# A change to a kernel

A Trainium2 kernel in raw Bass. Each change is traced through the code before it is run; then its result is given, and at the end why.

## The inputs

From the reference program:

~~~python
kernel_name = 'mk_xattn_ffn_d1_seqx_r4_23f5b4'
~~~

The reference program's inputs, by name, type and shape:

~~~text
x: float32 [4, 512, 512]
itok_BxS_13_99985: int32 [4, 512]
ctx_2048: float32 [4, 512, 512]
L0_ffn_w_gate: float32 [2048, 512]
L0_ffn_w_up: float32 [2048, 512]
L0_ffn_w_down: float32 [512, 2048]
L0_ffn_ln_weight: float32 [2048]
~~~

## The kernel

This version passes the check below. Parts that the changes do not touch are left out, as marked.

~~~python
from contextlib import ExitStack
import concourse.bass as bass
from concourse import mybir
ALU = mybir.AluOpType
ACT = mybir.ActivationFunctionType
AXX = mybir.AxisListType.X
F32 = mybir.dt.float32
F16 = mybir.dt.float16
BF16 = mybir.dt.bfloat16
I32 = mybir.dt.int32
ABSMAX = bass.bass_isa.ReduceOp.absmax
SUM = bass.bass_isa.ReduceOp.add
P = 128
ROUNDER = 1.5 * 2.0**23
LN_EPS = 1e-5
RMS_EPS = 1e-6
QUANT_EPS = 1e-5
QMAX = 127.0
VOCAB = 25000
XN_SCALE = 2.0**10
def routed_experts_then_quantised_ffn(
    nc: bass.Bass,
# ... lines 23 to 30 left out
):
    T, D = x.shape
    E = experts.shape[0]
    F = w_gate.shape[0]
    KC = D // P
    NT = T // P
    NX = E - 1
    NS = NX + NT
    CPP = T // P
    NC = F // D
    FK = F // P
    PER_EXPERT = VOCAB // E
    CE = 2 * KC * D
    WCH = 2048
    WN = D * F // P // WCH
    assert (T, D, E, F) == (2048, 512, 4, 2048) and experts.shape[1] == D and WN == 4
    ctx = ExitStack()
    with ctx:
        def sb(name, shape, dt):
            return ctx.enter_context(nc.sbuf_tensor(name, shape, dt))
        def sem(name):
            return ctx.enter_context(nc.semaphore(name))
        X1 = sb("X1", [P, NT * D], F32)
        CT = sb("CT", [P, E * CE], F16)
        WT = sb("WT", [P, 3 * D * F // P], BF16)
        STAGE = sb("STAGE", [P, 2 * WN * WCH], F32)
        xn = sb("xn", [P, D], F32)
        xhl = [sb(f"xhl{i}", [P, 2 * D], F16) for i in range(2)]
# ... lines 59 to 63 left out
        w_tern = sb("w_tern", [P, WCH], BF16)
# ... lines 65 to 70 left out
        C_SCALE, Z_SCALE, H_SCALE, Y_SCALE, IR, IB, RR, BB = (sc[:, i:i + 1] for i in range(8))
# ... lines 72 to 79 left out
        wmean = sb("wmean", [P, 3], F32)
        wscale = sb("wscale", [P, 3], F32)
        wq127 = sb("wq127", [P, 3], F32)
        up0, down0 = F * D // P, 2 * F * D // P
# ... lines 84 to 88 left out
        def start(cols, dt=F32):
            n = cols if dt in (F32, I32) else (cols + 1) // 2
            a = Wf[:, at[0]:at[0] + n]
            at[0] += n
            assert at[0] <= up0 // 2
            return a if dt == F32 else a.bitcast(dt)
        ident = start(P)
        ltri = start(P, BF16)
        ones = start(P, BF16)
        iota_i = start(P, I32)
        iota_p = start(P)
        iota_h = iota_p[:, 0:NT]
        tpos_i = start(CPP, I32)
        tpos = start(CPP)
        row_i = start(NT, I32)
        row = start(NT)
        tile0_i = start(NT + 1, I32)
        tile0 = start(NT + 1)
        tok = start(CPP, I32)
        PAD = CPP // 2
        ge = start(NX * CPP, BF16).rearrange("p (b c) -> p b c", b=NX)
# ... lines 110 to 116 left out
        rank = start(CPP)
        rank_i = start(CPP, I32)
        hi_i = start(CPP, I32)
        lo_i = start(CPP, I32)
        lo_hot = start(CPP * P, F16).rearrange("p (c l) -> p c l", c=CPP)
        hi_f = start(CPP * NT).rearrange("p (c h) -> p c h", c=CPP)
# ... lines 123 to 131 left out
        xsum = start(NX * 2)
        S1 = STAGE[:, WN * WCH:]
        lnw = S1[:, 0:F]
        h = S1[:, F:2 * F]
        q1x = S1[:, 2 * F:2 * F + D]
        xc = S1[:, 2 * F + D:2 * F + 2 * D]
        x_rest = S1[:, 2 * F + 2 * D:].bitcast(BF16)
        qx = [x_rest[:, i * D:(i + 1) * D] for i in range(2)]
        qxT = [x_rest[:, (2 + i) * D:(3 + i) * D].rearrange("p (k t) -> p k t", k=KC) for i in range(2)]
        S0 = STAGE[:, 0:WN * WCH]
        hw = [S0[:, i * F:(i + 1) * F] for i in range(2)]
        q1h = S0[:, 2 * F:3 * F]
# ... lines 144 to 149 left out
        g_b = [g_a[:, :], h_a[:, :]]
        oidx = sb("oidx", [P, 2], I32)
        stb = sb("stb", [P, 2, 6], F32)
        mvb = sb("mvb", [P, 2, 2], F32)
        sx = sb("sx", [P, 2, 10], F32)
        sh = sb("sh", [P, 2, 13], F32)
        psum = ctx.enter_context(nc.psum_tensor("psum", [P, 8 * 512], F32))
# ... lines 157 to 162 left out
        NB = len(ct_ps)
        tok_in = sem("tok_in")
        ctx_in = [sem(f"ctx_in{e}") for e in range(E)]
        x_in = [sem(f"x_in{s}") for s in range(NS)]
        w_in = [sem(f"w_in{c}") for c in range(3 * WN)]
        lnw_in = sem("lnw_in")
        consts = sem("consts")
        consts_f = sem("consts_f")
# ... lines 171 to 180 left out
        scale_ok = sem("scale_ok")
        ct_ps_ok = sem("ct_ps_ok")
        ct_hi = sem("ct_hi")
        ct_lo = sem("ct_lo")
# ... lines 185 to 188 left out
        xn_ok = sem("xn_ok")
        xh_ok = sem("xh_ok")
        xl_ok = sem("xl_ok")
        xT_ok = [sem(f"xT_ok{i}") for i in range(2)]
        z_ok = sem("z_ok")
        g_ok = sem("g_ok")
        h_ok = sem("h_ok")
        hh_ok = sem("hh_ok")
        hl_ok = sem("hl_ok")
        hT_ok = [sem(f"hT_ok{i}") for i in range(2)]
        y_ok = sem("y_ok")
        added = sem("added")
        merged = sem("merged")
        w_abs = sem("w_abs")
        w_tot = sem("w_tot")
        w_mul = sem("w_mul")
        w_mean = sem("w_mean")
        w_r1 = sem("w_r1")
        w_r2 = sem("w_r2")
        w_q = sem("w_q")
        wT_ok = sem("wT_ok")
        b_bn = sem("b_bn")
        b_mv = sem("b_mv")
        b_ve = sem("b_ve")
        b_r = sem("b_r")
        b_neg = sem("b_neg")
        b_xc = sem("b_xc")
        b_max = sem("b_max")
        b_inv = sem("b_inv")
        b_f = sem("b_f")
        b_a = sem("b_a")
        b_gu = sem("b_gu")
        b_q1 = sem("b_q1")
        b_q = sem("b_q")
# ... lines 223 to 242 left out
        res_ok = sem("res_ok")
        oidx_ok = sem("oidx_ok")
        out_ok = [sem(f"out_ok{i}") for i in range(2)]
        stood_apart = sem("stood_apart")
        block = ctx.enter_context(nc.Block())
        def w_chunk(c):
            a = (c % (2 * WN)) * WCH
            return STAGE[:, a:a + WCH]
        def w_dram(c):
            w, j = divmod(c, WN)
            if w < 2:
                return (w_gate, w_up)[w][j * D:(j + 1) * D, :].rearrange("(c p) h -> p c h", p=P)
            return w_down[j * P:(j + 1) * P, :]
        def x_rows(s):
            return x_extra[s] if s < NX else X1[:, (s - NX) * D:(s - NX + 1) * D]
        ABS = {3 + c: c for c in range(3 * WN)}
        QUANT = {7 + c: c for c in range(3 * WN)}
        EXPERT_ORDER = [1, 2, 3, 0]
        def live(u):
            return not isinstance(u, int) or 0 <= u < NT
        def past(u, n):
            return not isinstance(u, int) or u >= n
        def col(t, c, n=1):
            return t[:, c:c + n]
        def apart(eng, u):
            if not isinstance(u, int):
                eng.sem_inc(stood_apart, 1)
        @block.sync
        def _(sp):
            sp.dma_start(tok, token_ids.rearrange("(p c) -> p c", p=P)).then_inc(tok_in, 16)
            for e in EXPERT_ORDER:
                sp.dma_start(S1[:, e * KC * D:(e + 1) * KC * D].rearrange("p (j d) -> p j d", j=KC),
                             experts[e].rearrange("(j p) d -> p j d", p=P)).then_inc(ctx_in[e], 16)
            for c in range(WN):
                sp.dma_start(w_chunk(c).rearrange("p (c h) -> p c h", c=WCH // D), w_dram(c)).then_inc(w_in[c], 16)
            def slot_xT(s):
                sp.wait_ge(xh_ok, s + 1)
                sp.wait_ge(xl_ok, s + 1)
                if s >= 2:
                    sp.wait_ge(z_ok, s - 1)
                sp.dma_start_transpose(out=xT[s % 2][:, :, :], in_=xhl[s % 2][:, :]).then_inc(xT_ok[s % 2], 16)
            def slot_hT(s):
                sp.wait_ge(hh_ok, s + 1)
                sp.wait_ge(hl_ok, s + 1)
                if s >= 2:
                    sp.wait_ge(y_ok, s - 1)
                sp.dma_start_transpose(out=hT[s % 2][:, :, :], in_=hhl[s % 2][:, :]).then_inc(hT_ok[s % 2], 16)
            def weights_T(c):
                sp.wait_ge(w_q, c + 1)
                if c == 3 * WN - 2:
                    sp.wait_ge(merged, NX)
                sp.dma_start_transpose(
                    out=WT[:, c * WCH:(c + 1) * WCH].rearrange("p (b t) -> p b t", b=WCH // P),
                    in_=w_tern[:, :]).then_inc(wT_ok, 16)
            def tile_qxT(u, par):
                sp.wait_ge(b_q, u + 1)
                apart(sp, u)
                if past(u, 2):
                    sp.wait_ge(gu_ok, NC * (u - 1))
                    apart(sp, u)
                sp.dma_start_transpose(out=qxT[par], in_=qx[par]).then_inc(b_qT[par], 16)
            def tile_qT(u, par):
                sp.wait_ge(q_ok, u + 1)
                apart(sp, u)
                if past(u, 2):
                    sp.wait_ge(d_ok, u - 1)
                    apart(sp, u)
                else:
                    sp.wait_ge(y_ok, NS)
                sp.dma_start_transpose(out=qT[par], in_=qh).then_inc(qT_ok[par], 16)
            slot_xT(0)
            slot_xT(1)
            for t in range(NS + 1):
                if t < NS:
                    slot_hT(t)
                if t + 2 < NS:
                    slot_xT(t + 2)
                if t - 1 in QUANT:
                    weights_T(QUANT[t - 1])
            tile_qxT(0, 0)
            tile_qxT(1, 1)
            def step(u, par):
                if live(u + 2):
                    tile_qxT(u + 2, par)
                if live(u - 1):
                    tile_qT(u - 1, 1 - par)
            for u in range(2):
                step(u, u % 2)
            with sp.Fori(2, NT - 3, 2) as u:
                step(u, 0)
                step(u + 1, 1)
            for u in range(NT - 2, NT + 1):
                step(u, u % 2)
            for i in range(2):
                sp.wait_ge(out_ok[i], 16 * NT // 2)
        @block.gpsimd
        def _(pool):
            nc.gpsimd.memset(half_neg[:, :], -0.5).then_inc(consts, 1)
            nc.gpsimd.iota(tpos_i, [[1, CPP]], base=0, channel_multiplier=CPP).then_inc(consts, 1)
            nc.gpsimd.iota(iota_i, [[1, P]], base=0, channel_multiplier=0).then_inc(consts, 1)
            nc.gpsimd.iota(row_i, [[P, NT]], base=0, channel_multiplier=1).then_inc(consts, 1)
            nc.gpsimd.iota(tile0_i, [[P, NT + 1]], base=0, channel_multiplier=0).then_inc(consts, 1)
            nc.gpsimd.memset(ones, 1.0).then_inc(consts, 1)
            nc.gpsimd.memset(ltri, 1.0).then_inc(consts, 1)
            nc.gpsimd.memset(ident, 0.0).then_inc(consts, 1)
            pool.wait_ge(consts, 8)
            nc.gpsimd.affine_select(out=ltri, in_=ltri, compare_op=ALU.is_gt, fill=0.0, base=0,
                                    pattern=[[1, P]], channel_multiplier=-1).then_inc(consts, 1)
            nc.gpsimd.affine_select(out=ident, in_=ident, compare_op=ALU.not_equal, fill=1.0, base=0,
                                    pattern=[[-1, P]], channel_multiplier=1).then_inc(consts, 1)
            def gather(s):
                nc.gpsimd.indirect_dma_start(x_rows(s), None, x,
                                             bass.IndirectOffsetOnAxis(ap=idx[:, s:s + 1], axis=0)
                                             ).then_inc(x_in[s], 16)
            def slot_r(s):
                pool.wait_ge(ln_ve, s + 1)
                if s >= 4:
                    pool.wait_ge(xn_ok, s - 3)
                nc.gpsimd.tensor_tensor(col(rx, s % 4), col(ve, s % 4), half_neg[:, :], ALU.pow).then_inc(ln_r, 1)
            pool.wait_ge(idx_ok, 1)
            gather(0)
            gather(1)
            gather(2)
            pool.wait_ge(nsq_ok, E)
            nc.gpsimd.partition_all_reduce(nsq[:, 4:8], nsq[:, 0:4], P, ABSMAX).then_inc(nmax_ok, 1)
            gather(3)
            slot_r(0)
            gather(4)
            slot_r(1)
            gather(5)
            slot_r(2)
            gathered = [6]
            for t in range(NS + 1):
                if t + 3 < NS:
                    slot_r(t + 3)
                for _ in range(2):
                    if gathered[0] < NS:
                        gather(gathered[0])
                        gathered[0] += 1
                if t - 1 in QUANT:
                    c = QUANT[t - 1]
                    pool.wait_ge(w_r2, c + 1)
                    if c:
                        pool.wait_ge(wT_ok, 16 * c)
                    nc.gpsimd.tensor_scalar(w_tern[:, :], w_chunk(c), 1.0, -ROUNDER, ALU.mult, ALU.add).then_inc(w_q, 1)
                if t in QUANT:
                    c = QUANT[t]
                    w = c // WN
                    pool.wait_ge(w_mean, w + 1)
                    nc.gpsimd.tensor_scalar(w_chunk(c), w_chunk(c), col(wscale, w), ROUNDER,
                                            ALU.mult, ALU.add).then_inc(w_r1, 1)
                if t + 1 in QUANT and QUANT[t + 1] % WN == 0:
                    c = QUANT[t + 1]
                    pool.wait_ge(w_abs, c + WN)
                    nc.gpsimd.partition_all_reduce(wtot[:, c:c + WN], wsum[:, c:c + WN], P, SUM).then_inc(w_tot, 1)
            def x_scalars(u, par):
                pool.wait_ge(b_ve, u + 1)
                nc.gpsimd.tensor_tensor(sx[:, par, 1:2], sx[:, par, 0:1], half_neg[:, :], ALU.pow).then_inc(b_r, 1)
                pool.wait_ge(b_r, 2 * u + 1)
                apart(pool, u)
                nc.gpsimd.tensor_scalar(sx[:, par, 2:3], sx[:, par, 1:2], QMAX / QUANT_EPS, 0.0,
                                        ALU.mult, ALU.add).then_inc(b_r, 1)
            def x_steps(u, par):
                pool.wait_ge(b_max, u + 1)
                if past(u, 2):
                    pool.wait_ge(hb_ok, NC * (u - 1))
                apart(pool, u)
                nc.gpsimd.tensor_scalar(sx[:, par, 3:4], sx[:, par, 4:5], sx[:, par, 1:2], QUANT_EPS,
                                        ALU.mult, ALU.max).then_inc(b_a, 1)
                pool.wait_ge(b_a, u + 1)
                apart(pool, u)
                nc.gpsimd.tensor_scalar(sx[:, par, 6:8], wq127[:, 0:2], sx[:, par, 3:4], None,
                                        ALU.mult).then_inc(b_gu, 1)
            def weigh(u, par, c):
                pool.wait_ge(hb_ok, NC * u + c + 1)
                if past(u, 2):
                    pool.wait_ge(q1_ok, u - 1)
                nc.gpsimd.tensor_tensor(hw[par][:, c * D:(c + 1) * D], h[:, c * D:(c + 1) * D],
                                        lnw[:, c * D:(c + 1) * D], ALU.mult).then_inc(hw_ok, 1)
            def h_scalars(u, par):
                s = sh[:, par, :]
                pool.wait_ge(sq_ok, 2 * (u + 1))
                apart(pool, u)
                nc.gpsimd.tensor_scalar(s[:, 2:3], s[:, 0:1], s[:, 1:2], F * RMS_EPS, ALU.add, ALU.add).then_inc(p_v, 1)
                pool.wait_ge(p_v, u + 1)
                nc.gpsimd.tensor_tensor(s[:, 3:4], s[:, 2:3], half_neg[:, :], ALU.pow).then_inc(p_r, 1)
                pool.wait_ge(p_r, u + 1)
                apart(pool, u)
                nc.gpsimd.tensor_scalar(s[:, 4:5], s[:, 3:4], float(F) ** 0.5 * QMAX / QUANT_EPS, 0.0,
                                        ALU.mult, ALU.add).then_inc(p_rk, 1)
            def h_steps(u, par):
                s = sh[:, par, :]
                pool.wait_ge(v_m, u + 1)
                apart(pool, u)
                nc.gpsimd.tensor_scalar(s[:, 9:10], s[:, 7:8], s[:, 3:4], float(F) ** 0.5, ALU.mult, ALU.mult).then_inc(p_a, 1)
                pool.wait_ge(p_a, 2 * u + 1)
                apart(pool, u)
                nc.gpsimd.tensor_scalar(s[:, 10:11], s[:, 9:10], QUANT_EPS, 0.0, ALU.max, ALU.add).then_inc(p_a, 1)
                pool.wait_ge(p_a, 2 * u + 2)
                if past(u, 2):
                    pool.wait_ge(res_ok, u - 1)
                apart(pool, u)
                nc.gpsimd.tensor_scalar(s[:, 11:12], s[:, 10:11], wq127[:, 2:3], None, ALU.mult).then_inc(p_d, 1)
            def scatter(u, par):
                if past(u, 2):
                    pool.wait_ge(out_ok[par], (u - par) * 8)
                nc.gpsimd.tensor_copy(oidx[:, par:par + 1], idx[:, bass.ds(u + NX, 1)]).then_inc(oidx_ok, 1)
                pool.wait_ge(oidx_ok, u + 1)
                pool.wait_ge(res_ok, u + 1)
                apart(pool, u)
                nc.gpsimd.indirect_dma_start(out, bass.IndirectOffsetOnAxis(ap=oidx[:, par:par + 1], axis=0),
                                             res[par], None).then_inc(out_ok[par], 16)
            for u in range(2):
                x_scalars(u, u)
                x_steps(u, u)
            pool.wait_ge(lnw_in, 16)
            pool.wait_ge(w_q, 3 * WN)
            def step(u, par):
                if live(u):
                    weigh(u, par, 0)
                if live(u - 1):
                    h_steps(u - 1, 1 - par)
                if live(u):
                    weigh(u, par, 1)
                if live(u + 2):
                    x_scalars(u + 2, par)
                if live(u):
                    weigh(u, par, 2)
                if live(u + 2):
                    x_steps(u + 2, par)
                if live(u - 3):
                    scatter(u - 3, 1 - par)
                if live(u):
                    weigh(u, par, 3)
                    h_scalars(u, par)
# ... lines 478 to 485 left out
        def _(act):
            for n, e in enumerate(EXPERT_ORDER):
                act.wait_ge(ctx_in[e], 16)
                if n:
                    act.wait_ge(nsq_ok, n)
                nc.scalar.activation(CTf[:, 0:KC * D], S1[:, e * KC * D:(e + 1) * KC * D], ACT.Square,
                                     accum_out=col(nsq, e)).then_inc(nsq_ok, 1)
            act.wait_ge(scale_ok, 1)
            act.wait_ge(nsq_ok, E)
            def slot_xh(s):
                act.wait_ge(xn_ok, s + 1)
                if s >= 2:
                    act.wait_ge(xT_ok[s % 2], 16 * (s // 2))
                nc.scalar.activation(xhl[s % 2][:, 0:D], xn[:, :], ACT.Copy).then_inc(xh_ok, 1)
            for g in range(E * KC):
                e, k = EXPERT_ORDER[g // KC], g % KC
                act.wait_ge(ct_ps_ok, g + 1)
                a = e * CE + k * D
                nc.scalar.activation(CT[:, a:a + D], ct_ps[g % NB], ACT.Copy, scale=C_SCALE).then_inc(ct_hi, 1)
                if g in (4, 5):
                    slot_xh(g - 4)
            for c in range(WN, 2 * WN):
                act.dma_start(w_chunk(c).rearrange("p (c h) -> p c h", c=WCH // D), w_dram(c)).then_inc(w_in[c], 16)
            for t in range(NS):
                act.wait_ge(z_ok, t + 1)
                if t:
                    act.wait_ge(h_ok, t)
                nc.scalar.activation(g_a[:, :], z_ps[t % 2], ACT.Silu, scale=Z_SCALE).then_inc(g_ok, 1)
                if t + 2 < NS:
                    slot_xh(t + 2)
                act.wait_ge(h_ok, t + 1)
                if t >= 2:
                    act.wait_ge(hT_ok[t % 2], 16 * (t // 2))
                nc.scalar.activation(hhl[t % 2][:, 0:D], h_a[:, :], ACT.Copy).then_inc(hh_ok, 1)
                if t in ABS:
                    c = ABS[t]
                    act.wait_ge(w_in[c], 16)
                    if c:
                        act.wait_ge(w_abs, c)
                    nc.scalar.activation(w_junk, w_chunk(c), ACT.Abs, accum_out=col(wsum, c)).then_inc(w_abs, 1)
                if t - 2 in QUANT and QUANT[t - 2] < WN:
                    c = QUANT[t - 2]
                    act.wait_ge(w_q, c + 1)
                    act.dma_start(w_chunk(c + 2 * WN), w_dram(c + 2 * WN)).then_inc(w_in[c + 2 * WN], 16)
            act.wait_ge(w_q, 2 * WN)
            act.dma_start(lnw, ln_weight.partition_broadcast(P)).then_inc(lnw_in, 16)
            def tile_xc(u, par):
                act.wait_ge(b_neg, u + 1)
                if past(u, 1):
                    act.wait_ge(b_q1, u)
                nc.scalar.activation(xc, X1[:, bass.ds(u * D, D)], ACT.Identity, bias=sx[:, par, 5:6]).then_inc(b_xc, 1)
            def tile_qx(u, par):
                act.wait_ge(b_q1, u + 1)
                if past(u, 2):
                    act.wait_ge(b_qT[par], 8 * (u - par))
                nc.scalar.activation(qx[par], q1x, ACT.Copy, bias=-ROUNDER).then_inc(b_q, 1)
            def silu(u, par, c):
                act.wait_ge(gate_ok, NC * u + c + 1)
                if past(u, 1) or c >= 2:
                    act.wait_ge(hb_ok, NC * u + c - 1)
                nc.scalar.activation(g_b[c % 2], gate_ps[c % 2], ACT.Silu, scale=sx[:, par, 6:7]).then_inc(gs_ok, 1)
            def square(u, par, half):
                act.wait_ge(hb_ok, NC * u + 2 * (half + 1))
                if past(u, 1) or half:
                    act.wait_ge(sq_ok, 2 * u + half)
                if past(u, 2):
                    act.wait_ge(p_v, u - 1)
                nc.scalar.activation(junk, h[:, half * F // 2:(half + 1) * F // 2], ACT.Square,
                                     accum_out=sh[:, par, half:half + 1]).then_inc(sq_ok, 1)
            def tile_q(u, par):
                act.wait_ge(q1_ok, u + 1)
                if past(u, 1):
                    act.wait_ge(qT_ok[1 - par], 8 * (u + par))
                nc.scalar.activation(qh, q1h, ACT.Copy, bias=-ROUNDER).then_inc(q_ok, 1)
            act.wait_ge(hl_ok, NS)
            act.wait_ge(hh_ok, NS)
# ... lines 562 to 564 left out
            act.wait_ge(y_ok, NS)
            act.wait_ge(w_q, 3 * WN)
            def step(u, par):
                if live(u):
                    act.wait_ge(b_gu, u + 1)
                    silu(u, par, 0)
                if live(u - 1):
                    tile_q(u - 1, 1 - par)
                if live(u):
                    silu(u, par, 1)
                if live(u + 2):
                    tile_xc(u + 2, par)
                if live(u):
                    silu(u, par, 2)
                    square(u, par, 0)
                if live(u + 2):
                    tile_qx(u + 2, par)
                if live(u):
                    silu(u, par, 3)
                    square(u, par, 1)
# ... lines 585 to 592 left out
        def _(pe):
# ... lines 594 to 597 left out
            def transpose_group(g):
                e, k = EXPERT_ORDER[g // KC], g % KC
                if k == 0:
                    pe.wait_ge(ctx_in[e], 16)
                if g >= NB:
                    pe.wait_ge(ct_lo, g - NB + 1)
                for j in range(KC):
                    a = (e * KC + j) * D + k * P
                    last = nc.tensor.transpose(ct_ps[g % NB][:, j * P:(j + 1) * P], S1[:, a:a + P], ident)
                last.then_inc(ct_ps_ok, 1)
            for g in range(NB):
                transpose_group(g)
# ... lines 610 to 613 left out
            last.then_inc(inv_ok, 1)
            for g in range(NB, E * KC):
                transpose_group(g)
            pe.wait_ge(off_ok, 1)
            def product(ps, rows, off):
                n = 0
                for k in range(KC):
                    for part, cpart in ((0, 0), (0, 1), (1, 0)):
                        n += 1
                        last = nc.tensor.matmul(ps, rows[:, part * KC + k, :],
                                                CT[:, bass.ds(off + (cpart * KC + k) * D, D)],
                                                start=(n == 1), stop=(n == 3 * KC))
                return last
            def slot_z(s, par):
                off = pe.value_load(off_i[0:1, bass.ds(s, 1)], min_val=0, max_val=(E - 1) * CE)
                pe.wait_ge(xT_ok[par], 8 * (s - par) + 16)
                if past(s, 2):
                    pe.wait_ge(h_ok, s - 1)
                product(z_ps[par], xT[par], off).then_inc(z_ok, 1)
            def slot_y(s, par):
                off = pe.value_load(off_i[0:1, bass.ds(s, 1)], min_val=0, max_val=(E - 1) * CE)
                pe.wait_ge(hT_ok[par], 8 * (s - par) + 16)
                if past(s, 2):
                    pe.wait_ge(added, s - 1)
                product(y_ps[par], hT[par], off).then_inc(y_ok, 1)
            for t in range(5):
                if t <= 2:
                    pe.wait_ge(ct_lo, (2 * NB - 1, 2 * NB, E * KC)[t])
                slot_z(t, t % 2)
                if t >= 2:
# ... lines 644 to 651 left out
            def gate_up(u, par):
                pe.wait_ge(b_qT[par], 8 * (u - par) + 16)
                for c in range(NC):
                    for w, ps, done in ((0, gate_ps, gate_ok), (1, up_ps, gu_ok)):
                        if past(u, 1) or c >= 2:
                            pe.wait_ge(hb_ok, NC * u + c - 1)
                        block_w = WT[:, w * up0 + c * WCH:w * up0 + (c + 1) * WCH].rearrange(
                            "p (c k i) -> p k c i", c=WCH // D, k=KC)
                        for k in range(KC):
                            last = nc.tensor.matmul(ps[c % 2].rearrange("p (c i) -> p c i", i=P), qxT[par][:, k, :],
                                                    block_w[:, k, :, :], start=(k == 0), stop=(k == KC - 1))
                        last.then_inc(done, 1)
            def down(u, par):
                pe.wait_ge(qT_ok[par], 8 * (u - par) + 16)
                if past(u, 2):
                    pe.wait_ge(res_ok, u - 1)
                rows_w = WT[:, down0:].rearrange("p (c k i) -> p k c i", c=KC, k=FK)
                for k in range(FK):
                    last = nc.tensor.matmul(d_ps[par].rearrange("p (c i) -> p c i", i=P), qT[par][:, k, :],
                                            rows_w[:, k, :, :], start=(k == 0), stop=(k == FK - 1))
                last.then_inc(d_ok, 1)
            pe.wait_ge(wT_ok, 16 * 2 * WN)
            pe.wait_ge(w_abs, 3 * WN)
            for u in range(2):
                gate_up(u, u)
            pe.wait_ge(wT_ok, 16 * 3 * WN)
            pe.wait_ge(added, NS)
            for u in range(2, 4):
# ... lines 680 to 689 left out
        def _(dve):
            done = [0]
            def link(ins):
                done[0] += 1
                ins.then_inc(chain, 1)
                dve.wait_ge(chain, done[0])
            def bc(ap, n):
                return ap.unsqueeze(2).to_broadcast([P, ap.shape[1], n])
# ... lines 698 to 728 left out
            dve.wait_ge(chain, done[0])
            link(nc.vector.tensor_tensor(val[:, 0:NX, :], val[:, 0:NX, :], pg, ALU.subtract))
            link(nc.vector.tensor_tensor(dlt, val[:, 1:, :], val[:, 0:NX, :], ALU.subtract))
            link(nc.vector.tensor_tensor(dlt, dlt, ge, ALU.mult))
            link(nc.vector.tensor_tensor(rank, val[:, 0, :], dlt[:, 0, :], ALU.add))
# ... lines 734 to 753 left out
            dve.wait_ge(chain, done[0])
            link(nc.vector.tensor_tensor(hot, gt[:, :, 1:], gt[:, :, 0:NT], ALU.subtract))
            dve.wait_ge(inv_ok, 1)
            link(nc.vector.tensor_copy(inv_f, inv_ps[:, 0:NT]))
# ... lines 758 to 763 left out
            dve.wait_ge(nmax_ok, 1)
            link(nc.vector.tensor_reduce(sc[:, 0:1], nsq[:, 4:8], AXX, ALU.max))
            link(nc.vector.tensor_scalar(sc[:, 1:2], sc[:, 0:1], 2.0**-80, 2.0**80, ALU.max, ALU.min))
            b_int = sc[:, 1:2].bitcast(I32)
            nc.vector.tensor_scalar(bits[:, 0:1], b_int, 24, 23, ALU.logical_shift_right, ALU.logical_shift_left).then_inc(chain, 1)
            nc.vector.tensor_scalar(bits[:, 1:2], b_int, 23, 23, ALU.logical_shift_right, ALU.logical_shift_left).then_inc(chain, 1)
# ... lines 770 to 789 left out
            nc.vector.tensor_scalar(off_i[:, NX:], s1[0:1, :], float(CE), None, ALU.mult).then_inc(off_ok, 1)
            def group_lo(g):
                e, k = EXPERT_ORDER[g // KC], g % KC
                a = e * CE + k * D
                dve.wait_ge(ct_hi, g + 1)
                nc.vector.scalar_tensor_tensor(CT[:, a + KC * D:a + (KC + 1) * D], ct_ps[g % NB], C_SCALE,
                                               CT[:, a:a + D], ALU.mult, ALU.subtract).then_inc(ct_lo, 1)
            def slot_stats(s):
                dve.wait_ge(x_in[s], 16)
                if s >= 2:
                    dve.wait_ge(ln_mv, s - 1)
                nc.vector.bn_stats(st[:, s % 2, :], x_rows(s)).then_inc(ln_bn, 1)
                dve.wait_ge(ln_bn, s + 1)
                if s >= 4:
                    dve.wait_ge(xn_ok, s - 3)
                nc.vector.bn_aggr(mv[:, s % 4, :], st[:, s % 2, :]).then_inc(ln_mv, 1)
                dve.wait_ge(ln_mv, s + 1)
                if s >= 4:
                    dve.wait_ge(ln_r, s - 3)
                nc.vector.tensor_scalar(col(ve, s % 4), mv[:, s % 4, 1:2], LN_EPS, XN_SCALE**-2,
                                        ALU.add, ALU.mult).then_inc(ln_ve, 1)
            def slot_xn(s):
                dve.wait_ge(ln_r, s + 1)
                if s:
                    dve.wait_ge(xh_ok, s)
                    dve.wait_ge(xl_ok, s)
                nc.vector.tensor_scalar(xn[:, :], x_rows(s), mv[:, s % 4, 0:1], col(rx, s % 4),
                                        ALU.subtract, ALU.mult).then_inc(xn_ok, 1)
            def slot_xl(s):
                dve.wait_ge(xh_ok, s + 1)
                nc.vector.tensor_tensor(xhl[s % 2][:, D:], xn[:, :], xhl[s % 2][:, 0:D], ALU.subtract).then_inc(xl_ok, 1)
            def slot_add(s):
                dve.wait_ge(y_ok, s + 1)
                dve.wait_ge(xn_ok, s + 1)
                if s < NX:
                    nc.vector.tensor_scalar(y_extra[s], y_ps[s % 2], col(mask, s), None, ALU.mult).then_inc(added, 1)
                else:
                    nc.vector.scalar_tensor_tensor(x_rows(s), y_ps[s % 2], col(mask, s), x_rows(s),
                                                   ALU.mult, ALU.add).then_inc(added, 1)
            for g in range(2):
                group_lo(g)
            slot_stats(0)
            group_lo(2)
            group_lo(3)
            slot_xn(0)
            slot_stats(1)
            group_lo(4)
            slot_xl(0)
            slot_xn(1)
            group_lo(5)
            slot_stats(2)
            slot_xl(1)
            for g in range(6, E * KC):
                group_lo(g)
            link(nc.vector.tensor_tensor(t1, er, ei, ALU.subtract))
            nc.vector.tensor_scalar(hot[:, 0:NX - 1, :], er[:, 1:, :], -1.0, 1.0, ALU.mult, ALU.add).then_inc(chain, 1)
            nc.vector.tensor_tensor(s2, t1[:, 0, :], t1[:, 1, :], ALU.add).then_inc(chain, 1)
            done[0] += 2
            dve.wait_ge(chain, done[0])
            link(nc.vector.tensor_tensor(s2, s2, t1[:, 2, :], ALU.add))
            nc.vector.tensor_scalar(mask[:, NX:], s2, 0.0, Y_SCALE, ALU.is_equal, ALU.mult).then_inc(mask_ok, 1)
            link(nc.vector.tensor_tensor(t1[:, 0:NX - 1, :], t1[:, 0:NX - 1, :], hot[:, 0:NX - 1, :], ALU.mult))
            link(nc.vector.tensor_reduce(xsum[:, 0:NX], t1, AXX, ALU.add))
            nc.vector.tensor_scalar(mask[:, 0:NX], xsum[:, 0:NX], Y_SCALE, None, ALU.mult).then_inc(mask_ok, 1)
            link(nc.vector.tensor_scalar(gt, gt, -1.0, 1.0, ALU.mult, ALU.add))
            link(nc.vector.tensor_reduce(xsum[:, NX:], gt[:, :, 1:NT], AXX, ALU.add))
            link(nc.vector.tensor_scalar(tau_i[:, :], xsum[0:1, NX:], float(D), None, ALU.mult))
            dve.wait_ge(mask_ok, 2)
            for t in range(NS + 3):
                if t + 2 < NS:
                    slot_xn(t + 2)
                if t + 3 < NS:
                    slot_stats(t + 3)
                if t < NS:
                    dve.wait_ge(g_ok, t + 1)
                    if t:
                        dve.wait_ge(hh_ok, t)
                        dve.wait_ge(hl_ok, t)
                    nc.vector.scalar_tensor_tensor(h_a[:, :], z_ps[t % 2], H_SCALE, g_a[:, :],
                                                   ALU.mult, ALU.mult).then_inc(h_ok, 1)
                if t in QUANT:
                    c = QUANT[t]
                    dve.wait_ge(w_r1, c + 1)
                    nc.vector.tensor_scalar(w_chunk(c), w_chunk(c), ROUNDER + 1, ROUNDER - 1,
                                            ALU.min, ALU.max).then_inc(w_r2, 1)
                if t < NS:
                    dve.wait_ge(hh_ok, t + 1)
                    nc.vector.tensor_tensor(hhl[t % 2][:, D:], h_a[:, :], hhl[t % 2][:, 0:D], ALU.subtract).then_inc(hl_ok, 1)
                if t >= 3:
                    slot_add(t - 3)
                if t + 2 < NS:
                    slot_xl(t + 2)
                if t + 1 in QUANT and QUANT[t + 1] % WN == 0:
                    w = QUANT[t + 1] // WN
                    dve.wait_ge(w_tot, w + 1)
                    link(nc.vector.tensor_reduce(col(wmean, w), wtot[:, w * WN:(w + 1) * WN], AXX, ALU.add))
                    link(nc.vector.tensor_scalar(col(wmean, w), col(wmean, w), 1.0 / (D * F), QUANT_EPS,
                                                 ALU.mult, ALU.max))
                    link(nc.vector.tensor_scalar(col(wq127, w), col(wmean, w), 1.0 / QMAX, None, ALU.mult))
                    nc.vector.reciprocal(col(wscale, w), col(wmean, w)).then_inc(w_mean, 1)
                if t == NS - 2:
                    dve.wait_ge(xn_ok, NS)
                    dve.wait_ge(added, t - 2)
                    for b in range(NX):
                        if b:
                            dve.wait_ge(merged, b)
                        tau = dve.value_load(tau_i[0:1, b:b + 1], min_val=0, max_val=(NT - 1) * D)
# ... lines 897 to 913 left out
            def tile_round(u, par):
                dve.wait_ge(b_xc, u + 1)
                if past(u, 2):
                    dve.wait_ge(b_a, u - 1)
                nc.vector.tensor_reduce(sx[:, par, 4:5], xc, AXX, ALU.max, apply_absolute_value=True).then_inc(b_max, 1)
                dve.wait_ge(b_max, u + 1)
                nc.vector.reciprocal(sx[:, par, 8:9], sx[:, par, 4:5]).then_inc(b_inv, 1)
                dve.wait_ge(b_inv, u + 1)
                dve.wait_ge(b_r, 2 * (u + 1))
                nc.vector.tensor_scalar(sx[:, par, 9:10], sx[:, par, 8:9], QMAX, sx[:, par, 2:3],
                                        ALU.mult, ALU.min).then_inc(b_f, 1)
                dve.wait_ge(b_f, u + 1)
                if past(u, 1):
                    dve.wait_ge(b_q, u)
                nc.vector.tensor_scalar(q1x, xc, sx[:, par, 9:10], ROUNDER, ALU.mult, ALU.add).then_inc(b_q1, 1)
            def hidden(u, par, c):
                dve.wait_ge(gs_ok, NC * u + c + 1)
                dve.wait_ge(gu_ok, NC * u + c + 1)
                if past(u, 1):
                    dve.wait_ge(sq_ok, 2 * u - 1 + c // 2)
                    dve.wait_ge(hw_ok, NC * (u - 1) + c + 1)
                nc.vector.scalar_tensor_tensor(h[:, c * D:(c + 1) * D], up_ps[c % 2], sx[:, par, 7:8], g_b[c % 2],
                                               ALU.mult, ALU.mult).then_inc(hb_ok, 1)
            def hidden_max(u, par, half):
                dve.wait_ge(hw_ok, NC * u + 2 * (half + 1))
                if past(u, 2):
                    dve.wait_ge(v_m, u - 1)
                nc.vector.tensor_reduce(sh[:, par, 5 + half:6 + half], hw[par][:, half * F // 2:(half + 1) * F // 2],
                                        AXX, ALU.max, apply_absolute_value=True).then_inc(hm_ok, 1)
            def hidden_factor(u, par):
                s = sh[:, par, :]
                dve.wait_ge(hm_ok, 2 * (u + 1))
                if past(u, 2):
                    dve.wait_ge(p_a, 2 * (u - 1))
                nc.vector.tensor_tensor(s[:, 7:8], s[:, 5:6], s[:, 6:7], ALU.max).then_inc(v_m, 1)
                dve.wait_ge(v_m, u + 1)
                nc.vector.reciprocal(s[:, 8:9], s[:, 7:8]).then_inc(v_i, 1)
                dve.wait_ge(v_i, u + 1)
                dve.wait_ge(p_rk, u + 1)
                nc.vector.tensor_scalar(s[:, 12:13], s[:, 8:9], QMAX, s[:, 4:5], ALU.mult, ALU.min).then_inc(v_f, 1)
            def hidden_round(u, par):
                dve.wait_ge(v_f, u + 1)
                if past(u, 1):
                    dve.wait_ge(q_ok, u)
                nc.vector.tensor_scalar(q1h, hw[par], sh[:, par, 12:13], ROUNDER, ALU.mult, ALU.add).then_inc(q1_ok, 1)
            def result(u, par):
                dve.wait_ge(d_ok, u + 1)
                dve.wait_ge(p_d, u + 1)
                if past(u, 2):
                    dve.wait_ge(out_ok[par], 8 * (u - par))
                nc.vector.scalar_tensor_tensor(res[par], d_ps[par], sh[:, par, 11:12], X1[:, bass.ds(u * D, D)],
                                               ALU.mult, ALU.add).then_inc(res_ok, 1)
            dve.wait_ge(added, NS)
            dve.wait_ge(w_q, 2 * WN)
            for u in range(2):
                tile_stats(u, u)
                tile_round(u, u)
            dve.wait_ge(w_q, 3 * WN)
            dve.wait_ge(y_ok, NS)
            def step(u, par):
                if live(u - 3):
                    result(u - 3, 1 - par)
                if live(u - 1):
                    hidden_factor(u - 1, 1 - par)
                if live(u):
                    hidden(u, par, 0)
                if live(u - 1):
                    hidden_round(u - 1, 1 - par)
                if live(u):
                    hidden(u, par, 1)
                if live(u + 2):
                    tile_stats(u + 2, par)
                if live(u):
                    hidden(u, par, 2)
                    hidden_max(u, par, 0)
                if live(u + 2):
                    tile_round(u + 2, par)
                if live(u):
                    hidden(u, par, 3)
                    hidden_max(u, par, 1)
# ... lines 994 to 1000 left out
def kernel(x, itok_BxS_13_99985, ctx_2048, L0_ffn_w_gate, L0_ffn_w_up, L0_ffn_w_down, L0_ffn_ln_weight):
# ... lines 1002 to 1016 left out
    args = [nc.dram_tensor(n, a.shape, mybir.dt.from_np(a.dtype), kind="ExternalInput").ap() for n, a in arrays.items()]
    args.append(nc.dram_tensor("out_dram", rows.shape, mybir.dt.from_np(rows.dtype), kind="ExternalOutput").ap())
# ... lines 1019 to 1022 left out
~~~

## The check

Each version is built for the chip and then run in the instruction-level simulator with its race detector on. The run must end, and the outputs must be finite and agree with the reference within bounds. A version can fail by a data race, a semaphore race, a deadlock, NaN or inf, wrong values, a read of memory that it has not written, or a refusal by the build. The simulator fills memory that was never written with NaN and refuses most reads of bytes that still belong to an earlier tile.

## Change 1, to the kernel above

~~~diff
--- before.py
+++ after.py
@@ -201,10 +201,8 @@
         merged = sem("merged")
         w_abs = sem("w_abs")
         w_tot = sem("w_tot")
-        w_mul = sem("w_mul")
         w_mean = sem("w_mean")
-        w_r1 = sem("w_r1")
-        w_r2 = sem("w_r2")
+        w_int = sem("w_int")
         w_q = sem("w_q")
         wT_ok = sem("wT_ok")
         b_bn = sem("b_bn")
@@ -255,8 +253,9 @@
             return w_down[j * P:(j + 1) * P, :]
         def x_rows(s):
             return x_extra[s] if s < NX else X1[:, (s - NX) * D:(s - NX + 1) * D]
-        ABS = {3 + c: c for c in range(3 * WN)}
-        QUANT = {7 + c: c for c in range(3 * WN)}
+        ABS = {1 + c: c for c in range(3 * WN)}
+        QUANT = {5 + c if c < 3 * WN - 2 else NS - 3 * WN + c: c for c in range(3 * WN)}
+        LOAD = {c - 2: c for c in range(2, 2 * WN)} | {c - WN * 2 + 6: c for c in range(2 * WN, 3 * WN)}
         EXPERT_ORDER = [1, 2, 3, 0]
         def live(u):
             return not isinstance(u, int) or 0 <= u < NT
@@ -273,8 +272,15 @@
             for e in EXPERT_ORDER:
                 sp.dma_start(S1[:, e * KC * D:(e + 1) * KC * D].rearrange("p (j d) -> p j d", j=KC),
                              experts[e].rearrange("(j p) d -> p j d", p=P)).then_inc(ctx_in[e], 16)
-            for c in range(WN):
-                sp.dma_start(w_chunk(c).rearrange("p (c h) -> p c h", c=WCH // D), w_dram(c)).then_inc(w_in[c], 16)
+            def load(c, halves=(0, 1)):
+                for i in halves:
+                    if c < 2 * WN:
+                        part = slice(i * WCH // D // 2, (i + 1) * WCH // D // 2)
+                        to = w_chunk(c).rearrange("p (c h) -> p c h", h=D)[:, part, :]
+                        sp.dma_start(to, w_dram(c)[:, part, :]).then_inc(w_in[c], 16)
+                    else:
+                        part = slice(i * WCH // 2, (i + 1) * WCH // 2)
+                        sp.dma_start(w_chunk(c)[:, part], w_dram(c)[:, part]).then_inc(w_in[c], 16)
             def slot_xT(s):
                 sp.wait_ge(xh_ok, s + 1)
                 sp.wait_ge(xl_ok, s + 1)
@@ -310,15 +316,29 @@
                 else:
                     sp.wait_ge(y_ok, NS)
                 sp.dma_start_transpose(out=qT[par], in_=qh).then_inc(qT_ok[par], 16)
+            sp.wait_ge(x_in[2], 16)
+            load(0)
             slot_xT(0)
+            load(1)
             slot_xT(1)
             for t in range(NS + 1):
+                if t in LOAD:
+                    c = LOAD[t]
+                    if c == WN:
+                        sp.wait_ge(ct_ps_ok, E * KC)
+                    if c < 2 * WN:
+                        load(c, (0,))
+                if t + 2 < NS:
+                    slot_xT(t + 2)
+                if t in LOAD and LOAD[t] < 2 * WN:
+                    load(LOAD[t], (1,))
                 if t < NS:
                     slot_hT(t)
-                if t + 2 < NS:
-                    slot_xT(t + 2)
                 if t - 1 in QUANT:
                     weights_T(QUANT[t - 1])
+                if t in LOAD and LOAD[t] >= 2 * WN:
+                    load(LOAD[t])
+            sp.dma_start(lnw, ln_weight.partition_broadcast(P)).then_inc(lnw_in, 16)
             tile_qxT(0, 0)
             tile_qxT(1, 1)
             def step(u, par):
@@ -359,6 +379,9 @@
                 if s >= 4:
                     pool.wait_ge(xn_ok, s - 3)
                 nc.gpsimd.tensor_tensor(col(rx, s % 4), col(ve, s % 4), half_neg[:, :], ALU.pow).then_inc(ln_r, 1)
+            def slot_xl(s):
+                pool.wait_ge(xh_ok, s + 1)
+                nc.gpsimd.tensor_tensor(xhl[s % 2][:, D:], xn[:, :], xhl[s % 2][:, 0:D], ALU.subtract).then_inc(xl_ok, 1)
             pool.wait_ge(idx_ok, 1)
             gather(0)
             gather(1)
@@ -366,31 +389,29 @@
             pool.wait_ge(nsq_ok, E)
             nc.gpsimd.partition_all_reduce(nsq[:, 4:8], nsq[:, 0:4], P, ABSMAX).then_inc(nmax_ok, 1)
             gather(3)
+            gather(4)
             slot_r(0)
-            gather(4)
+            gather(5)
+            slot_xl(0)
             slot_r(1)
-            gather(5)
+            gather(6)
+            slot_xl(1)
             slot_r(2)
-            gathered = [6]
+            gathered = [7]
             for t in range(NS + 1):
                 if t + 3 < NS:
                     slot_r(t + 3)
-                for _ in range(2):
+                for _ in range(2 if t < 8 else 0):
                     if gathered[0] < NS:
                         gather(gathered[0])
                         gathered[0] += 1
-                if t - 1 in QUANT:
-                    c = QUANT[t - 1]
-                    pool.wait_ge(w_r2, c + 1)
-                    if c:
-                        pool.wait_ge(wT_ok, 16 * c)
-                    nc.gpsimd.tensor_scalar(w_tern[:, :], w_chunk(c), 1.0, -ROUNDER, ALU.mult, ALU.add).then_inc(w_q, 1)
+                if t + 2 < NS:
+                    slot_xl(t + 2)
                 if t in QUANT:
                     c = QUANT[t]
-                    w = c // WN
-                    pool.wait_ge(w_mean, w + 1)
-                    nc.gpsimd.tensor_scalar(w_chunk(c), w_chunk(c), col(wscale, w), ROUNDER,
-                                            ALU.mult, ALU.add).then_inc(w_r1, 1)
+                    pool.wait_ge(w_mean, c // WN + 1)
+                    nc.gpsimd.tensor_scalar(w_chunk(c).bitcast(I32), w_chunk(c), col(wscale, c // WN), 0.0,
+                                            ALU.mult, ALU.add).then_inc(w_int, 1)
                 if t + 1 in QUANT and QUANT[t + 1] % WN == 0:
                     c = QUANT[t + 1]
                     pool.wait_ge(w_abs, c + WN)
@@ -504,31 +525,23 @@
                 nc.scalar.activation(CT[:, a:a + D], ct_ps[g % NB], ACT.Copy, scale=C_SCALE).then_inc(ct_hi, 1)
                 if g in (4, 5):
                     slot_xh(g - 4)
-            for c in range(WN, 2 * WN):
-                act.dma_start(w_chunk(c).rearrange("p (c h) -> p c h", c=WCH // D), w_dram(c)).then_inc(w_in[c], 16)
             for t in range(NS):
+                if t + 2 < NS:
+                    slot_xh(t + 2)
                 act.wait_ge(z_ok, t + 1)
                 if t:
                     act.wait_ge(h_ok, t)
                 nc.scalar.activation(g_a[:, :], z_ps[t % 2], ACT.Silu, scale=Z_SCALE).then_inc(g_ok, 1)
-                if t + 2 < NS:
-                    slot_xh(t + 2)
                 act.wait_ge(h_ok, t + 1)
                 if t >= 2:
                     act.wait_ge(hT_ok[t % 2], 16 * (t // 2))
                 nc.scalar.activation(hhl[t % 2][:, 0:D], h_a[:, :], ACT.Copy).then_inc(hh_ok, 1)
                 if t in ABS:
                     c = ABS[t]
-                    act.wait_ge(w_in[c], 16)
+                    act.wait_ge(w_in[c], 32)
                     if c:
                         act.wait_ge(w_abs, c)
                     nc.scalar.activation(w_junk, w_chunk(c), ACT.Abs, accum_out=col(wsum, c)).then_inc(w_abs, 1)
-                if t - 2 in QUANT and QUANT[t - 2] < WN:
-                    c = QUANT[t - 2]
-                    act.wait_ge(w_q, c + 1)
-                    act.dma_start(w_chunk(c + 2 * WN), w_dram(c + 2 * WN)).then_inc(w_in[c + 2 * WN], 16)
-            act.wait_ge(w_q, 2 * WN)
-            act.dma_start(lnw, ln_weight.partition_broadcast(P)).then_inc(lnw_in, 16)
             def tile_xc(u, par):
                 act.wait_ge(b_neg, u + 1)
                 if past(u, 1):
@@ -815,9 +828,6 @@
                     dve.wait_ge(xl_ok, s)
                 nc.vector.tensor_scalar(xn[:, :], x_rows(s), mv[:, s % 4, 0:1], col(rx, s % 4),
                                         ALU.subtract, ALU.mult).then_inc(xn_ok, 1)
-            def slot_xl(s):
-                dve.wait_ge(xh_ok, s + 1)
-                nc.vector.tensor_tensor(xhl[s % 2][:, D:], xn[:, :], xhl[s % 2][:, 0:D], ALU.subtract).then_inc(xl_ok, 1)
             def slot_add(s):
                 dve.wait_ge(y_ok, s + 1)
                 dve.wait_ge(xn_ok, s + 1)
@@ -834,11 +844,9 @@
             slot_xn(0)
             slot_stats(1)
             group_lo(4)
-            slot_xl(0)
+            group_lo(5)
             slot_xn(1)
-            group_lo(5)
             slot_stats(2)
-            slot_xl(1)
             for g in range(6, E * KC):
                 group_lo(g)
             link(nc.vector.tensor_tensor(t1, er, ei, ALU.subtract))
@@ -867,18 +875,18 @@
                         dve.wait_ge(hl_ok, t)
                     nc.vector.scalar_tensor_tensor(h_a[:, :], z_ps[t % 2], H_SCALE, g_a[:, :],
                                                    ALU.mult, ALU.mult).then_inc(h_ok, 1)
-                if t in QUANT:
-                    c = QUANT[t]
-                    dve.wait_ge(w_r1, c + 1)
-                    nc.vector.tensor_scalar(w_chunk(c), w_chunk(c), ROUNDER + 1, ROUNDER - 1,
-                                            ALU.min, ALU.max).then_inc(w_r2, 1)
+                if t >= 3:
+                    slot_add(t - 3)
                 if t < NS:
                     dve.wait_ge(hh_ok, t + 1)
                     nc.vector.tensor_tensor(hhl[t % 2][:, D:], h_a[:, :], hhl[t % 2][:, 0:D], ALU.subtract).then_inc(hl_ok, 1)
-                if t >= 3:
-                    slot_add(t - 3)
-                if t + 2 < NS:
-                    slot_xl(t + 2)
+                if t - 1 in QUANT:
+                    c = QUANT[t - 1]
+                    dve.wait_ge(w_int, c + 1)
+                    if c:
+                        dve.wait_ge(wT_ok, 16 * c)
+                    nc.vector.tensor_scalar(w_tern[:, :], w_chunk(c).bitcast(I32), 1.0, -1.0,
+                                            ALU.min, ALU.max).then_inc(w_q, 1)
                 if t + 1 in QUANT and QUANT[t + 1] % WN == 0:
                     w = QUANT[t + 1] // WN
                     dve.wait_ge(w_tot, w + 1)
~~~

### Trace

**Step 1, hunks in order.**
- Semaphores `w_mul`, `w_r1` and `w_r2` go; `w_int` comes.
- `ABS`, `QUANT` and the new `LOAD` retime the weight chunks.
- SP gets a `load` in two halves, a wait on `x_in[2]`, a new loop order and the `lnw` DMA.
- Pool gets `slot_xl` and an earlier `gather(6)`. One fp32 to int32 op replaces its two weight ops.
- ACT loses the weight DMAs, the `lnw` DMA and their waits. `slot_xh` moves up, and the `w_in` wait becomes 32.
- DVE loses `slot_xl`, moves `slot_add` ahead of the `hl_ok` op, and writes `w_tern` from int32.

**Step 2, the tables.** NX=3, NT=16, NS=19, WN=4.
- `ABS` is t=1..12 for c=0..11.
- `QUANT` is t=5..14 for c=0..9, then 17 for c=10 and 18 for c=11.
- `LOAD` is t=0..5 for c=2..7 and t=6..9 for c=8..11. Chunks 0 and 1 load before the loop.

Every chunk appears once. No key collides, since 14 < 17.

**Step 3, shapes of the halves.** For c<8, `w_dram(c)` is [128, 4, 512], and the slices 0:2 and 2:4 match `w_chunk` viewed with h=512. For c≥8 the source is [128, 2048], cut at 1024. Each chunk gets two DMAs of 16, and the only printed wait is `w_in[c], 32`. That value needs both full counts, so partial completions cannot satisfy it.

**Step 4, is the destination free at each load?** Chunks 0..3 used to be loaded at the start with no wait, so S0 has no earlier owner. Chunk 4 (SP t=2) falls in S1, where the experts lie. `sp.wait_ge(ct_ps_ok, E * KC)` covers PE's sixteen transposes. ACT's `Square` reads of S1 come before `act.wait_ge(nsq_ok, E)`, then `ct_hi`, then DVE `ct_lo`, then the later `ct_ps_ok`; closed transitively. Chunk 8 (t=6) reuses slot 0. `weights_T(0)` precedes it in SP and waits `w_q` 1, which DVE raises on finishing its read of chunk 0. Likewise t=9 waits `w_q` 4 before chunk 11 goes to slot 3.

**Step 5, weight pipeline by hand.** At t=4 ACT runs ABS(3), giving `w_abs` 4. Pool's reduce at t=4 waits 4, and DVE at t=4 computes the mean. Pool at t=5 waits `w_mean` 1 and raises `w_int` 1. DVE at t=6 waits that and raises `w_q` 1, and SP at t=6 transposes.

For c=4, the reduce at t=8 needs `w_abs` 8, from ABS(7) at t=8; `load(7)` was at SP t=5. For c=8, the reduce at t=12 needs 12; `load(11)` was at SP t=9. For c=11, Pool runs at t=18 and DVE at t=19, waiting `wT_ok` 176. That comes from `weights_T(10)` at SP t=18. SP's last trip is t=19, so `weights_T(11)` is emitted. `w_tern` now has one writer, guarded by `wT_ok` 16c. No cycle appears.

**Step 6, merged and the WT arena.** `weights_T(10)` still sits at SP t=18 and waits `merged` 3, which DVE issues at t=17. Chunks 0..9 come earlier than before. The `start` arena lies inside chunks 4..7 by its assert. DVE's scratch links and the last `group_lo` precede `w_q` 1, PE's `ident` reads are behind `ct_lo`, and SP waits `w_q`. Ordered.

**Step 7, `slot_xl` on Pool.** It reads `xn` and the fp16 half, both in SBUF, and writes fp16 in SBUF; no PSUM operand, so the move breaks no PSUM rule. `pool.wait_ge(xh_ok, s + 1)` follows ACT's waits on `xn_ok` and `xT_ok`, so both RAW and WAR are covered. DVE rewrites `xn` only after `xl_ok` s.

Does the prelude cycle? DVE `slot_xn(0)` leads to ACT `slot_xh(0)` after g=4, then Pool `slot_xl(0)` and `slot_r(1)`. DVE `group_lo(5)` needs `ct_hi` 6, which ACT gives after `slot_xh(0)`. Then `slot_xn(1)` waits `ln_r` 2 and `xl_ok` 1, both available. ACT `slot_xh(1)` and Pool `slot_xl(1)` follow, and DVE's `slot_stats(2)` feeds `slot_r(2)`. It advances.

**Step 8, middle trip t=7.** DVE `slot_xn(9)` needs `ln_r` 10 and `xl_ok` 9, both from Pool t=6. `slot_stats(10)` lets Pool `slot_r(10)` go. ACT `slot_xh(9)` needs `xn_ok` 10 and the transpose of slot 7, issued at SP t=5. Pool `slot_xl(9)` follows. DVE `slot_add(4)` needs `y_ok` 5. `slot_y(4)` needs hT of slot 4 from SP t=4 and `added` 3, not this trip's `hl_ok`. Last, t=16 does slot 18. Gathers reach index 18 at t=5, ahead of their readers.

**Step 9, `slot_add` moved up.** After the merge at t=17, `slot_add(15)` at t=18 reads an X1 tile that the merge may have written. The `hh_ok` 19 wait used to come before it and now comes after. Whether DVE waits for `merged` 3 after its last merge is in omitted lines; no fault can be asserted. The printed loop waits `merged, b` between merges, and the h product intervenes.

**Step 10, removed ACT waits.** `act.wait_ge(w_q, 2 * WN)` once preceded ACT's writes to `xc` and `qx`, all inside chunk 6. `tile_xc` waits `b_neg`, which is used after DVE's own `w_q` 8 wait and its whole loop; the incrementing line in `tile_stats` is left out. `lnw` is chunk 4's slot, and SP has waited `w_q` 12 through `weights_T(11)`. `w_junk` is used from t=1 rather than t=3; its declaration is not printed.

**Step 11, the numbers.** Pool writes `w*scale + 0.0` to int32 in place of the bias by ROUNDER. If the conversion rounds to nearest, clamping to ±1 gives the same ternary values. If it truncates, values between 0.5 and 1 in magnitude become 0 and the result is wrong. The Trainium skill says integers are converted around fp32 compute on VectorE but does not give a rounding mode. DVE then reads int32, clamps and writes bf16 ±1 or 0, which is exact for values below 2^24. The same-size in-place output lands element on element. The question stays open, with nothing on the page pointing to truncation.

**Step 12, weighing.** Orders and counts close everywhere they are printed. The riskiest new access is the load of chunks 8..11 over quantised slots, closed by `sp.wait_ge(w_q, c + 1)` in `weights_T`. The residual risks are the int32 rounding, first as wrong values, and then the X1 read after the merge. The forecast is a pass.

Verdict before the run: it passes the check (chance of passing: 75 in 100).

### Result

The version passed the check.

## Why change 1 passed

A near version deadlocked:

~~~text
DeadlockException: Deadlock detected!
simulate(): machine quiescent with 14 timeline(s) still parked — deadlock:
  Core 0: DVE waits for SP, SP waits for DVE.
  The program has branches, so an instruction said to be still to come may never run.
  Core 0: DVE is stuck at I-3568 (TensorScalarPtr, kernel.py:889): wT_ok (Sem178) is 160 and must be >= 176. SP I-245 (DmaTransposeAnt, kernel.py:301) would add 16, but SP is stuck at it; 1 more instruction would add to it.
  Core 0: SP is stuck at I-245 (DmaTransposeAnt, kernel.py:301): merged (Sem171) is 0 and must be >= 3. DVE I-3580 (TensorTensor
~~~

From that version to this one:

~~~diff
--- before.py
+++ after.py
@@ -202,5 +202,4 @@
         w_abs = sem("w_abs")
         w_tot = sem("w_tot")
-        w_mul = sem("w_mul")
         w_mean = sem("w_mean")
         w_int = sem("w_int")
@@ -256,5 +255,5 @@
             return x_extra[s] if s < NX else X1[:, (s - NX) * D:(s - NX + 1) * D]
         ABS = {1 + c: c for c in range(3 * WN)}
-        QUANT = {5 + c: c for c in range(3 * WN)}
+        QUANT = {5 + c if c < 3 * WN - 2 else NS - 3 * WN + c: c for c in range(3 * WN)}
         LOAD = {c - 2: c for c in range(2, 2 * WN)} | {c - WN * 2 + 6: c for c in range(2 * WN, 3 * WN)}
         EXPERT_ORDER = [1, 2, 3, 0]
~~~

The easiest place to break is the order of the last two weight chunks around the merge. `weights_T(10)` waits `sp.wait_ge(merged, NX)`, with `NX` = 3. DVE issues the merge only at `t == NS - 2` = 17, after that trip's weight block. That block now waits `dve.wait_ge(wT_ok, 16 * c)`.

The line that keeps it right is `QUANT = {5 + c if c < 3 * WN - 2 else NS - 3 * WN + c: ...}`. It puts chunk 10 at 17 and chunk 11 at 18, so DVE's weight ops for them fall at t=18 (wait 160) and t=19 (wait 176), after the merge. At t=17, `t - 1` = 16 is not in `QUANT`, so the block is skipped.

In the near version `5 + c` gives 15 and 16. At t=17 DVE handles chunk 11 and waits for 16 × 11 = 176, ahead of the merge in its own stream. Only `weights_T(10)`, issued by SP at t=16, can raise 160 to 176, and it waits for `merged` 3. The message prints this cycle: `wT_ok` 160 against 176, `merged` 0 against 3. The removed `w_mul` has no printed use.

The kernel before the change was protected twice: `7 + c` also gave 17 and 18, and the `wT_ok` wait stood on Pool. The rule comes from the code and the message.

The trace in hindsight. The forecast was right. Steps 5 and 6 come nearest to the deciding place: they put chunk 11's DVE op at t=19 with wait 176, `weights_T(10)` at SP t=18 and the merge at t=17. They never set DVE's new `wT_ok` wait beside the merge in DVE's order, nor note that t=17 has no weight op; step 12 ranks another access as the riskiest. No step's conclusion is false, but step 4 miscounts: its "sixteen transposes" are sixteen groups of four, and `ct_ps_ok` counts the groups.

Steps 9 and 10 leaned on left-out lines and step 11 on a guess about rounding. The pass settles, for the simulator, that no race was reported on X1 or the reused staging, and that the int32 conversion gives values within bounds on these inputs. The chip's rounding remains not run.

To carry over. When a wait moves to another engine's in-order stream, list what that stream issues after it, and check that the awaited increment does not itself depend on one of those later instructions, especially at the last trips of a retimed schedule.
